# A change to a kernel

A Trainium2 kernel in raw Bass. Each change is traced through the code before it is run; then its result is given, and at the end why.

## The inputs

From the reference program:

~~~python
kernel_name = 'mk_cond_resid_d2_seqx_r8_f7ff6c'
~~~

The reference program's inputs, by name, type and shape:

~~~text
x: float32 [128, 32, 512]
itok_B_78_3631: int32 [128]
itok_B_2_6: int32 [128]
L0_cond_log_dt: float32 [32]
L0_cond_C: float32 [32, 64, 2]
L0_cond_log_A_real: float32 [32, 64]
L0_cond_A_imag: float32 [32, 64]
L0_cond_D: float32 [32]
L1_cond_W_gate: float32 [1376, 512]
L1_cond_W_up: float32 [1376, 512]
L1_cond_W_down: float32 [512, 1376]
L1_cond_A_gate: float32 [1, 16, 16, 512]
L1_cond_B_gate: float32 [1, 16, 1376, 16]
L1_cond_A_up: float32 [1, 16, 16, 512]
L1_cond_B_up: float32 [1, 16, 1376, 16]
L1_cond_A_down: float32 [1, 16, 16, 1376]
L1_cond_B_down: float32 [1, 16, 512, 16]
~~~

## The kernel

This version passes the check below. Parts that the changes do not touch are left out, as marked.

~~~python
from contextlib import ExitStack
import concourse.bass as bass
from concourse import mybir
F32 = mybir.dt.float32
F16 = mybir.dt.float16
I32 = mybir.dt.int32
ALU = mybir.AluOpType
ACT = mybir.ActivationFunctionType
P = 128
NB, NH, NL = 128, 32, 512
NST = 64
FF = 1376
R = 16
NAD = 16
KL = NL // P
FT = (FF + P - 1) // P
FLAST = FF - (FT - 1) * P
FH0 = 6 * P
FH1 = FF - FH0
FHS = [FH0, FH1]
CA, CC = 16, 32
KROW = NL + P
NW = 2 * KL * FF + FT * NL
WD0 = 2 * KL * FF
WCH = WD0 // NH
TB = 8
NT = NB // TB
TOK = TB * NH
Q = TOK // P
assert WD0 % NH == 0 and WCH <= NL
S_X, S_W, S_T, S_ACT, S_T2 = 8.0, 256.0, 4.0, 4.0, 2.0
G_SCALE = S_X * S_W
O_SCALE = S_ACT * S_W
assert S_T * S_W == 0.5 * G_SCALE and S_T2 * S_W == 0.5 * O_SCALE
TWO_PI = 6.283185307179586
TURN = 6.283185
LN2 = 0.6931471805599453
LN2_HI = 0.693145751953125
LN2_LO = LN2 - LN2_HI
MAGIC = 12582912.0
EXP_C = [1 / 5040, 1 / 720, 1 / 120, 1 / 24, 1 / 6, 0.5, 1.0, 1.0]
NLA = 2 * KL * R * NAD // 4
NLB = FF // 2
OFF_B = 4 * NLA
OFF_AD = OFF_B + 8 * NLB
NLD = 4 * FT * R
OFF_BD = OFF_AD + 4 * NLD
def build(nc, xt, wall, lora, par, dvec, length, adapter, out):
    ctx = ExitStack()
    with ctx:
        def sb(name, shape, dt):
            return ctx.enter_context(nc.sbuf_tensor(name, shape, dt))
        def sem(name):
            return ctx.enter_context(nc.semaphore(name))
        krev = nc.dram_tensor("krev", [NH, KROW], F32, kind="Internal").ap()
        a_scr = nc.dram_tensor("a_scr", [NAD, P, 2, 2 * KL * R], F16, kind="Internal").ap()
        b_scr = nc.dram_tensor("b_scr", [NAD, 3, R, 2, FF], F16, kind="Internal").ap()
        ad_scr = nc.dram_tensor("ad_scr", [NAD, P, 2, FT * R], F16, kind="Internal").ap()
        bd_scr = nc.dram_tensor("bd_scr", [NAD, 2, R, 2, NL], F16, kind="Internal").ap()
# ... lines 60 to 90 left out
        adapter_sb = sb("adapter_sb", [1, NB], I32)
        wf = [w_hi[:, :].bitcast(F32), w_lo[:, :].bitcast(F32)]
        NE = CA + CC + 1
        NX = NH * NE
        def tmp(i, n0, shape):
            n = 1
            for s in shape:
                n *= s
            v = wf[i][:, n0:n0 + n]
            if len(shape) == 2:
                v = v.rearrange("p (a b) -> p a b", a=shape[0])
            return v
# ... lines 103 to 117 left out
        lenf = wf[1][:, at1 + 64 + KL * NB + NB:at1 + 64 + KL * NB + 2 * NB]
        at1 += 64 + KL * NB + 2 * NB
        zrow = wf[1][0:NH, at1:at1 + P]
        onehot = wf[1][0:1, at1 + P:at1 + P + CA]
        dval = wf[1][0:1, at1 + P + CA:at1 + P + CA + NH]
        small0 = at1 + P + CA + NH
        s0 = [0]
        def col(n=NH):
            s0[0] += n
            assert small0 + s0[0] <= NW // 2
            return wf[1][:, small0 + s0[0] - n:small0 + s0[0]]
        params = col(5 * NH)
        ex_in = params[:, 0:2 * NH]
        a_im, c_re, c_im = [params[:, i * NH:(i + 1) * NH] for i in (2, 3, 4)]
        ex_k, ex_r, ex_p, ex_o = [col(2 * NH) for _ in range(4)]
        eg_k, eg_r, eg_p, eg_u, eg_o, t_im = [col() for _ in range(6)]
        a_re, d_re, d_im, e_re, e_im, w_re, w_im, den, ct_re, ct_im, u1, u2, coef_p, coef_q = \
            [col() for _ in range(14)]
        ps = ctx.enter_context(nc.psum_tensor("ps", [P, 8, 512], F32))
        s_par = sem("s_par")
        s_x = sem("s_x")
        s_pool = sem("s_pool")
        s_v = sem("s_v")
        s_a = sem("s_a")
        s_k = sem("s_k")
        s_kd = sem("s_kd")
        assert FT % 2 == 1
        HB = 4
        HT = 8
        B_AT = (2, 4)
        AD_AT = 6
        SPLIT_AT = {2: (0, 1), 3: (2,), 4: (3, 4), 5: (5,), 6: (6,), 7: (7, 8), 8: (9,), 9: (10,)}
        BD_AT = (2, 6)
        assert NH // HT * 2 == 8
        s_s = [sem(f"s_s{i}") for i in range(HB)]
        s_r = sem("s_r")
        s_w = [sem(f"s_w{i}") for i in range(HB)]
        s_y = sem("s_y")
        s_ym = sem("s_ym")
        s_x1 = sem("s_x1")
        s_wh = sem("s_wh")
        s_wl = sem("s_wl")
        s_ai = [sem(f"s_ai{i}") for i in range(4)]
        s_ah0 = sem("s_ah0")
        s_al0 = sem("s_al0")
        s_as = sem("s_as")
        s_bi = [sem(f"s_bi{i}") for i in range(2)]
        s_bh = sem("s_bh")
        s_bl = sem("s_bl")
        s_bs = [sem(f"s_bs{i}") for i in range(2)]
        s_adi = sem("s_adi")
# ... lines 169 to 202 left out
        def wait(eng, s, v):
            if not isinstance(v, int) or v > 0:
                eng.wait_ge(s, v)
        block = ctx.enter_context(nc.Block())
        NPAR = 4
        def parts(flat, n):
            return flat[:, 0:2 * n].bitcast(F32), flat[:, 2 * n:3 * n], flat[:, 3 * n:4 * n]
        def piece_a(i):
            return parts(up_lora[:, 2 * FF * i:2 * FF * (i + 1)], NLA)
        def piece_b(blk):
            return parts(up_lora[:, 2 * FF * blk:2 * FF * (blk + 1)], NLB)
        def piece_ad():
            return parts(ad_buf[:].rearrange("p b e k r -> p (b e k r)"), NLD)
        def piece_bd():
            return parts(down_lora[:, :], NL)
        V_STEP = {}
        V_KSB = [0]
        G_STEP = {"exp": 22, "mag": 23, "fac2": 24}
        def vector_part_a(dve, v):
            n = [0]
            def step(ins, name=None):
                n[0] += 1
                ins.then_inc(s_v, 1)
                dve.wait_ge(s_v, n[0])
                if name:
                    V_STEP[name] = n[0]
            def exp_poly(x, k, r, p, o):
                step(v.tensor_scalar(k, x, 1 / LN2, -125.0, ALU.mult, ALU.max))
                step(v.tensor_scalar(k, k, 126.0, MAGIC, ALU.min, ALU.add))
                step(v.tensor_scalar(k, k, MAGIC, None, ALU.subtract))
                step(v.scalar_tensor_tensor(r, k, -LN2_HI, x, ALU.mult, ALU.add))
                step(v.scalar_tensor_tensor(r, k, -LN2_LO, r, ALU.mult, ALU.add))
                step(v.tensor_scalar(p, r, EXP_C[0], None, ALU.mult))
                for c in EXP_C[1:-1]:
                    step(v.scalar_tensor_tensor(p, p, c, r, ALU.add, ALU.mult))
                step(v.tensor_scalar(o.bitcast(I32), k, 127.0, 8388608.0, ALU.add, ALU.mult))
                step(v.scalar_tensor_tensor(o, p, 1.0, o, ALU.add, ALU.mult))
            def bc(x, m):
                return x.unsqueeze(2).to_broadcast([x.shape[0], NH, m])
            dve.wait_ge(s_par, 16 * NPAR)
            exp_poly(ex_in, ex_k, ex_r, ex_p, ex_o)
            dt = ex_o[:, 0:NH]
            step(v.tensor_scalar(a_re, ex_o[:, NH:2 * NH], -1.0, None, ALU.mult))
            step(v.tensor_tensor(d_re, a_re, dt, ALU.mult), "d_re")
            step(v.tensor_tensor(d_im, a_im, dt, ALU.mult))
            step(v.tensor_scalar(t_im, d_im, 1 / TWO_PI, None, ALU.mult))
            dve.wait_ge(s_pool, 13)
            lagb = lags.unsqueeze(1).to_broadcast([P, NH, NE])
            step(v.tensor_tensor(theta, bc(t_im, NE), lagb, ALU.mult))
            step(v.tensor_scalar(turns, theta, MAGIC, None, ALU.add))
            step(v.scalar_tensor_tensor(theta, turns, MAGIC, theta, ALU.subtract, ALU.subtract), "theta")
            top, low = slice(0, NST), slice(NST, 2 * NST)
            step(v.scalar_tensor_tensor(abs_t[:, :, 0:CA + 1], theta[:, :, 0:CA + 1], -1.0, theta[:, :, 0:CA + 1],
                                        ALU.mult, ALU.max), "abs_1")
            step(v.scalar_tensor_tensor(abs_t[top, :, FAC2], theta[top, :, FAC2], -1.0, theta[top, :, FAC2],
                                        ALU.mult, ALU.max), "abs_2")
            step(v.tensor_tensor(u1, a_re, a_re, ALU.mult))
            step(v.tensor_tensor(u2, a_im, a_im, ALU.mult))
            step(v.tensor_tensor(u1, u1, u2, ALU.add))
            step(v.reciprocal(den, u1))
            dve.wait_ge(s_a, 2)
            dve.wait_ge(s_g, G_STEP["exp"])
            step(v.tensor_tensor(e_re, eg_o, cos_t[:, :, STEP], ALU.mult))
            step(v.tensor_tensor(e_im, eg_o, sin_t[:, :, STEP], ALU.mult))
            step(v.tensor_scalar(e_re, e_re, 1.0, None, ALU.subtract))
            step(v.tensor_tensor(u1, e_re, a_re, ALU.mult))
            step(v.tensor_tensor(u2, e_im, a_im, ALU.mult))
            step(v.tensor_tensor(u1, u1, u2, ALU.add))
            step(v.tensor_tensor(w_re, u1, den, ALU.mult))
            step(v.tensor_tensor(u1, e_im, a_re, ALU.mult))
            step(v.tensor_tensor(u2, e_re, a_im, ALU.mult))
            step(v.tensor_tensor(u1, u1, u2, ALU.subtract))
            step(v.tensor_tensor(w_im, u1, den, ALU.mult))
            step(v.tensor_tensor(u1, c_re, w_re, ALU.mult))
            step(v.tensor_tensor(u2, c_im, w_im, ALU.mult))
            step(v.tensor_tensor(ct_re, u1, u2, ALU.subtract))
            step(v.tensor_tensor(u1, c_re, w_im, ALU.mult))
            step(v.tensor_tensor(u2, c_im, w_re, ALU.mult))
            step(v.tensor_tensor(ct_im, u1, u2, ALU.add))
            step(v.tensor_scalar(coef_p[top], ct_re[top], 2.0, None, ALU.mult))
            step(v.tensor_scalar(coef_p[low], ct_im[low], -2.0, None, ALU.mult))
            step(v.tensor_scalar(coef_q[top], ct_im[top], -2.0, None, ALU.mult))
            step(v.tensor_scalar(coef_q[low], ct_re[low], -2.0, None, ALU.mult))
            step(v.tensor_tensor(g1, bc(coef_p, CA), cos_t[:, :, FAC1], ALU.mult))
            step(v.tensor_tensor(g2, bc(coef_q, CA), sin_t[:, :, FAC1], ALU.mult))
            step(v.tensor_tensor(g1, g1, g2, ALU.add))
            dve.wait_ge(s_a, 5)
            step(v.tensor_tensor(g1, g1, mag_t[:, :, FAC1], ALU.mult), "factors")
# ... lines 291 to 300 left out
        def _(dve):
            v = nc.vector
            vector_part_a(dve, v)
            def head(h, j):
                dve.wait_ge(s_y, h + 1)
                v.tensor_tensor(ym[:, j % 2, :], ps[:, j % 2, :], mask.rearrange("p k b -> p (k b)"),
                                ALU.mult).then_inc(s_ym, 1)
                dve.wait_ge(s_wh, h + 1)
                v.scalar_tensor_tensor(w_lo[:, bass.ds(h * WCH, WCH)], wring[:, j % HB, 0:WCH], S_W,
                                       w_hi[:, bass.ds(h * WCH, WCH)], ALU.mult, ALU.subtract).then_inc(s_wl, 1)
                xs = x1[:, :, bass.ds(h, 1), :].rearrange("p k a b -> p k (a b)")
                dve.wait_ge(s_ym, h + 1)
                v.tensor_tensor(xs, xs, ym[:, j % 2, :].rearrange("p (k b) -> p k b", k=KL),
                                ALU.add).then_inc(s_x1, 1)
            def piece_b_lo(g, blk):
                raw, hi, lo = piece_b(blk)
                dve.wait_ge(s_bh, g * 2 + blk + 1)
                v.scalar_tensor_tensor(lo, raw, S_W, hi, ALU.mult, ALU.subtract).then_inc(s_bl, 1)
            def piece_ad_lo(g):
                raw, hi, lo = piece_ad()
                dve.wait_ge(s_adh, g + 1)
                v.scalar_tensor_tensor(lo, raw, S_W, hi, ALU.mult, ALU.subtract).then_inc(s_adl, 1)
            dve.wait_ge(s_x, 16 * (NH // HB))
            with dve.Fori(0, NH // HT) as g:
                for j in range(HT):
                    head(g * HT + j, j)
                    if j in B_AT:
                        piece_b_lo(g, B_AT.index(j))
                    if j == AD_AT:
                        piece_ad_lo(g)
            dve.wait_ge(s_x1, NH)
            def stage_lo(t, par):
                dve.wait_ge(s_xh, t + 1)
                for k in range(KL):
                    v.scalar_tensor_tensor(xstage[:, par, 1, k].rearrange("p b h -> p h b"),
                                           x1[:, k, :, bass.ds(t * TB, TB)], S_X,
                                           xstage[:, par, 0, k].rearrange("p b h -> p h b"),
                                           ALU.mult, ALU.subtract).then_inc(s_xl, 1)
            def lora_pairs(t):
                dve.wait_ge(s_ta, t + 1)
                for b in range(4):
                    rows = slice(32 * b, 32 * b + 32)
                    v.tensor_scalar(sel[rows].rearrange("p (q g) r -> p q (g r)", q=Q),
                                    ps[rows, 7, 0:Q * P].rearrange("p (q n) -> p q n", q=Q)
                                    [:, :, 2 * R * b:2 * R * b + 2 * R],
                                    S_T / G_SCALE, None, ALU.mult).then_inc(s_sel, 1)
                dve.wait_ge(s_sel, (t + 1) * 4)
                v.tensor_copy(val[:, :, 0, :], sel[:]).then_inc(s_val, 1)
                v.tensor_copy(val[:, :, 2, :], sel[:]).then_inc(s_val, 1)
                dve.wait_ge(s_val, t * 3 + 2)
                v.scalar_tensor_tensor(val[:, :, 1, :], sel[:], 1.0, val[:, :, 0, :], ALU.mult,
                                       ALU.subtract).then_inc(s_val, 1)
                dve.wait_ge(s_val, t * 3 + 3)
                wait(dve, s_tp, t)
                for j in range(2):
                    v.tensor_scalar(tt[:, :, j, :], val[:].rearrange("p n e r -> p n (e r)"),
                                    pair_sel[:, j:j + 1], None, ALU.mult).then_inc(s_tt, 1)
            def lora_down(t):
                dve.wait_ge(s_d, (t + 1) * FT)
                wait(dve, s_t2p, t)
                for b in range(4):
                    rows = slice(32 * b, 32 * b + 32)
                    v.tensor_scalar(t2[rows, :, 2 * R * b:2 * R * b + R], ps[rows, 4:6, R * b:R * b + R],
                                    S_T2 / O_SCALE, None, ALU.mult).then_inc(s_t2h, 1)
                dve.wait_ge(s_t2h, (t + 1) * 4)
                for b in range(4):
                    rows = slice(32 * b, 32 * b + 32)
                    v.scalar_tensor_tensor(t2[rows, :, 2 * R * b + R:2 * R * (b + 1)],
                                           ps[rows, 4:6, R * b:R * b + R], S_T2 / O_SCALE,
                                           t2[rows, :, 2 * R * b:2 * R * b + R],
                                           ALU.mult, ALU.subtract).then_inc(s_t2, 1)
            def down_turned(t):
                dve.wait_ge(s_t2p, t + 1)
                wait(dve, s_acc, t)
                v.tensor_copy(t2a[:], ps[:, 6, 0:P].bitcast(F16).rearrange("p (q n) -> p q n", q=Q))\
                    .then_inc(s_t2a, 1)
            def evacuate(t):
                dve.wait_ge(s_acc, t + 1)
                wait(dve, s_out, t * 16)
                v.tensor_scalar(out_sb[:, 1, :], ps[:, 3, :], 1 / O_SCALE, None, ALU.mult).then_inc(s_ev1, 1)
            def block_act(t, par, m):
                n = t * FT + m
                turn = (par + m) % 2
                rows = slice(0, min(P, FF - m * P))
                dve.wait_ge(s_sg, n + 1)
                v.scalar_tensor_tensor(af[rows, turn], ps[rows, turn, TOK:2 * TOK], S_ACT / G_SCALE,
                                       sg[rows, turn], ALU.mult, ALU.mult).then_inc(s_af, 1)
                dve.wait_ge(s_ah, n + 1)
                v.tensor_tensor(act_hl[rows, m, 1], af[rows, turn], act_hl[rows, m, 0],
                                ALU.subtract).then_inc(s_al, 1)
            def piece_bd_lo(i):
                raw, hi, lo = piece_bd()
                dve.wait_ge(s_bdh, i + 1)
                v.scalar_tensor_tensor(lo, raw, S_W, hi, ALU.mult, ALU.subtract).then_inc(s_bdl, 1)
            def down_lo(m):
                dve.wait_ge(s_wh, NH + m + 1)
                v.scalar_tensor_tensor(w_lo[:, WD0 + m * NL:WD0 + (m + 1) * NL], wring[:, m % HB, :], S_W,
                                       w_hi[:, WD0 + m * NL:WD0 + (m + 1) * NL], ALU.mult,
                                       ALU.subtract).then_inc(s_wl, 1)
            def tile(t, par, first, last):
                for m in range(FT):
                    block_act(t, par, m)
                    if first and m in BD_AT:
                        piece_bd_lo(BD_AT.index(m))
                    for d in SPLIT_AT.get(m, ()) if first else ():
                        down_lo(d)
                    if m == 0 and not first:
                        lora_down(t - 1)
                    if m == 1 and not first:
                        down_turned(t - 1)
                    if m == 2 and not first:
                        evacuate(t - 1)
                    if m == 3 and not last:
# ... lines 414 to 427 left out
        def _(act):
            s = nc.scalar
            def piece_a_hi(i):
                raw, hi, _ = piece_a(i)
                act.wait_ge(s_ai[i], 16)
                s.activation(hi, raw, ACT.Copy, scale=S_W).then_inc(s_ah0, 1)
                act.wait_ge(s_ah0, 2 * i + 1)
                s.activation(raw, raw, ACT.Copy, scale=S_W).then_inc(s_ah0, 1)
            def piece_b_hi(g, blk, first):
                raw, hi, _ = piece_b(blk)
                act.wait_ge(s_bi[blk], 16 * (g + 1))
                if not first:
                    act.wait_ge(s_bs[blk], 16 * 3 * g)
                s.activation(hi, raw, ACT.Copy, scale=S_W).then_inc(s_bh, 1)
            def piece_ad_hi(g, first):
                raw, hi, _ = piece_ad()
                act.wait_ge(s_adi, 16 * (g + 1))
                if not first:
                    act.wait_ge(s_ads, 16 * 2 * g)
                s.activation(hi, raw, ACT.Copy, scale=S_W).then_inc(s_adh, 1)
# ... lines 448 to 460 left out
            for i in range(4):
                piece_a_hi(i)
            def head(g, j, first):
                h = g * HT + j
                act.wait_ge(s_s[j % HB], 16 * (2 * g + j // HB + 1))
                if not first:
                    act.wait_ge(s_y, h - 1)
                s.activation(toep[:, j % 2, :], s_ring[:, j % HB, ::-1], ACT.Copy).then_inc(s_r, 1)
                act.wait_ge(s_w[j % HB], 16 * (2 * g + j // HB + 1))
                s.activation(w_hi[:, bass.ds(h * WCH, WCH)], wring[:, j % HB, 0:WCH], ACT.Copy, scale=S_W)\
                    .then_inc(s_wh, 1)
            def heads(g, first):
                for j in range(HT):
                    head(g, j, first and j < 2)
                    if j in B_AT:
                        piece_b_hi(g, B_AT.index(j), first)
                    if j == AD_AT:
                        piece_ad_hi(g, first)
# ... lines 479 to 484 left out
            def stage_hi_first():
                for h0, h1 in ((0, NH - HT), (NH - HT, NH)):
                    act.wait_ge(s_x1, h1)
                    last = s.activation(xstage[:, 0, 0, :, :, h0:h1].rearrange("p k b h -> p k h b"),
                                        x1[:, :, h0:h1, 0:TB], ACT.Copy, scale=S_X)
                last.then_inc(s_xh, 1)
            def stage_hi(t, par):
                wait(act, s_acc, t - 1)
                s.activation(xstage[:, par, 0].rearrange("p k b h -> p k h b"),
                             x1[:, :, :, bass.ds(t * TB, TB)], ACT.Copy, scale=S_X).then_inc(s_xh, 1)
            def pairs_turned(t, par):
                act.wait_ge(s_tp, t + 1)
                wait(act, s_gu, (t - 1) * FT)
                s.activation(t_mov[0:3 * 2 * R, par].rearrange("p g q n -> p (g q n)"),
                             ps[0:3 * 2 * R, 6, 0:2 * P].bitcast(F16), ACT.Copy).then_inc(s_tm, 1)
            def evacuate(t):
                act.wait_ge(s_acc, t + 1)
                wait(act, s_out, t * 16)
                s.activation(out_sb[:, 0, :], ps[:, 2, :], ACT.Copy, scale=1 / O_SCALE).then_inc(s_ev0, 1)
            def block_act(t, par, m):
                n = t * FT + m
                turn = (par + m) % 2
                rows = slice(0, min(P, FF - m * P))
                act.wait_ge(s_gu, n + 1)
                wait(act, s_af, n - 1)
                s.activation(sg[rows, turn], ps[rows, turn, 0:TOK], ACT.Silu, scale=1 / G_SCALE).then_inc(s_sg, 1)
                act.wait_ge(s_af, n + 1)
                wait(act, s_d, n + 1 - FT)
                s.activation(act_hl[rows, m, 0], af[rows, turn], ACT.Copy).then_inc(s_ah, 1)
            def piece_bd_hi(i):
                raw, hi, _ = piece_bd()
                act.wait_ge(s_bdi, 16 * (i + 1))
                wait(act, s_bds, 16 * 4 * i)
                s.activation(hi, raw, ACT.Copy, scale=S_W).then_inc(s_bdh, 1)
            def down_hi(m):
                act.wait_ge(s_w[m % HB], 16 * (NH // HB + m // HB + 1))
                s.activation(w_hi[:, WD0 + m * NL:WD0 + (m + 1) * NL], wring[:, m % HB, :], ACT.Copy,
                             scale=S_W).then_inc(s_wh, 1)
            def tile(t, par, first, last):
                for m in range(FT):
                    block_act(t, par, m)
                    if first and m in BD_AT:
                        piece_bd_hi(BD_AT.index(m))
                    for d in SPLIT_AT.get(m, ()) if first else ():
                        down_hi(d)
                    if m == 2 and not first:
                        evacuate(t - 1)
                    if m == 3 and not last:
                        stage_hi(t + 1, 1 - par)
                    if m == 8 and not last:
                        pairs_turned(t + 1, 1 - par)
            stage_hi_first()
            pairs_turned(0, 0)
            tile(0, 0, True, False)
            with act.Fori(0, (NT - 2) // 2) as g:
                tile(g * 2 + 1, 1, False, False)
                tile(g * 2 + 2, 0, False, False)
            tile(NT - 1, 1, False, True)
            evacuate(NT - 1)
        @block.tensor
        def _(pe):
            mm = nc.tensor.matmul
            pe.wait_ge(s_v, V_STEP["factors"])
            pe.wait_ge(s_g, G_STEP["fac2"])
            for h in range(NH):
                c0 = CC * (h % 16)
                mm(ps[0:CA, 4 + h // 16, c0:c0 + CC], g1[:, h, :], fac2[:, h, :],
                   start=(h % 16 == 0), stop=False, skip_group_check=True)
            for i in range(2):
                last = mm(ps[0:CA, 4 + i, CC - 1::CC], onehot, dval[:, 16 * i:16 * i + 16],
                          start=False, stop=True, skip_group_check=True)
            last.then_inc(s_k, 1)
            def head(h, j, first):
                pe.wait_ge(s_r, h + 1)
                if not first:
                    pe.wait_ge(s_ym, h - 1)
                for lk in range(KL):
                    for mk in range(lk + 1):
                        last = mm(ps[:, j % 2, lk * P:(lk + 1) * P], toep[:, j % 2, (lk - mk) * P:(lk - mk + 1) * P],
                                  x1[:, mk, bass.ds(h, 1), :].rearrange("p a b -> p (a b)"),
                                  start=(mk == 0), stop=(mk == lk))
                last.then_inc(s_y, 1)
            pe.wait_ge(s_x, 16 * (NH // HB))
            for j in range(HB):
                head(j, j, j < 2)
            with pe.Fori(1, NH // HB) as g:
                for j in range(HB):
                    head(g * HB + j, j, False)
            def lora_a(t, par):
                if not (isinstance(t, int) and t == 0):
                    pe.wait_ge(s_xl, (t + 1) * KL)
                pe.wait_ge(s_ga, 16 * TB * (t + 1))
                wait(pe, s_tt, t * 2)
                if isinstance(t, int) and t == 0:
                    pe.wait_ge(s_wl, NH)
                for q in range(Q):
                    for k in range(KL):
                        if isinstance(t, int) and t == 0:
                            pe.wait_ge(s_xl, k + 1)
                        for xe, ae in ((0, 0), (0, 1), (1, 0)):
                            last = mm(ps[:, 7, q * P:(q + 1) * P],
                                      xstage[:, par, xe, k, 4 * q:4 * q + 4, :].rearrange("p b h -> p (b h)"),
                                      a_buf[:, 4 * q:4 * q + 4, ae, k, :],
                                      start=(k == 0 and xe == 0 and ae == 0), stop=(k == KL - 1 and xe == 1))
                last.then_inc(s_ta, 1)
            def turn_pairs(t):
                pe.wait_ge(s_tt, (t + 1) * 2)
                wait(pe, s_t2a, t - 1)
                for g in range(2):
                    for q in range(Q):
                        last = nc.tensor.transpose(ps[0:3 * 2 * R, 6, (g * Q + q) * 64:(g * Q + q) * 64 + 64].bitcast(F16),
                                                   tt[:, q * 2 + g].rearrange("p j n -> p (j n)"), ident[:])
                last.then_inc(s_tp, 1)
            def gate_up(t, par, m, between=None):
                n = t * FT + m
                turn = (par + m) % 2
                f = min(P, FF - m * P)
                wait(pe, s_af, n - 1)
                if m * P == 0:
                    pe.wait_ge(s_gb[0], 16 * TB * (t + 1))
                if m * P == FH0:
                    pe.wait_ge(s_gb[1], 16 * TB * (t + 1))
                half = 1 if m * P >= FH0 else 0
                fo = m * P - half * FH0
                for g in range(2):
                    o = ps[0:f, turn, g * TOK:(g + 1) * TOK]
                    for k in range(KL):
                        c0 = (g * KL + k) * FF + m * P
                        for we, xe in ((0, 0), (0, 1), (1, 0)):
                            w = (w_hi, w_lo)[we]
                            mm(o, w[:, c0:c0 + f], xstage[:, par, xe, k].rearrange("p b h -> p (b h)"),
                               start=(k == 0 and we == 0 and xe == 0), stop=False)
                    if m == 0 and g == 0:
                        if between is not None:
                            between()
                        pe.wait_ge(s_tm, t + 1)
                    for j in range(4):
                        last = mm(ps[0:f, turn, g * TOK + 64 * j:g * TOK + 64 * j + 64],
                                  b_half[half][0:3 * 2 * R, j, g, fo:fo + f],
                                  t_mov[0:3 * 2 * R, par, g, j // 2, 64 * (j % 2):64 * (j % 2) + 64],
                                  start=False, stop=(j == 3))
                last.then_inc(s_gu, 1)
            def down(t, m):
                kf = min(P, FF - m * P)
                pe.wait_ge(s_al, t * FT + m + 1)
                if isinstance(t, int) and t == 0:
                    pe.wait_ge(s_wl, NH + m + 1)
                if m == 0:
                    pe.wait_ge(s_gad, 16 * TB * (t + 1))
                    wait(pe, s_ev0, t)
                    wait(pe, s_ev1, t)
                    wait(pe, s_t2, t * 4)
                for q in range(Q):
                    w = slice(WD0 + m * NL, WD0 + (m + 1) * NL)
                    for ae, we in ((0, 0), (0, 1), (1, 0)):
                        a = act_hl[0:kf, m, ae, q * P:(q + 1) * P]
                        first = m == 0 and ae == 0 and we == 0
                        mm(ps[:, 2 + q, :], a, (w_hi, w_lo)[we][0:kf, w], start=first, stop=False)
                        last = mm(ps[:, 4 + q, 0:4 * R], a, ad_buf[0:kf, 4 * q:4 * q + 4, we, m, :],
                                  start=first, stop=(m == FT - 1 and ae == 1))
                last.then_inc(s_d, 1)
            def turn_down(t):
                pe.wait_ge(s_t2, (t + 1) * 4)
                wait(pe, s_tm, t + 1)
                for q in range(Q):
                    last = nc.tensor.transpose(ps[:, 6, q * 64:q * 64 + 64].bitcast(F16), t2[:, q, :], ident[:])
                last.then_inc(s_t2p, 1)
            def finish(t, par):
                pe.wait_ge(s_t2a, t + 1)
                pe.wait_ge(s_gbd, 16 * TB * (t + 1))
                for q in range(Q):
                    for e in range(2):
                        mm(ps[:, 2 + q, :], t2a[:, q, :], bd_buf[:, q, e, :], start=False, stop=False)
                    for k in range(KL):
                        for e in range(2):
                            last = mm(ps[:, 2 + q, k * P:(k + 1) * P], xstage[:, par, e, k, 4 * q:4 * q + 4, :].rearrange("p b h -> p (b h)"),
                                      ident_x[:], start=False, stop=(k == KL - 1 and e == 1))
                last.then_inc(s_acc, 1)
            def tile(t, par, first, last):
                for m in range(FT):
                    gate_up(t, par, m, (lambda: turn_pairs(0)) if first and m == 0 else None)
                    if not first:
                        if m == 0:
# ... lines 668 to 670 left out
                        if m == 2:
                            finish(t - 1, 1 - par)
                    if m == 6 and not last:
                        lora_a(t + 1, 1 - par)
                    if m == 8 and not last:
                        turn_pairs(t + 1)
                    for d in (DOWN_AT_0 if first else DOWN_AT).get(m, ()):
                        down(t, d)
            DOWN_AT_0 = {8: (0, 1, 2, 3, 4), 9: (5, 6, 7), 10: (8, 9)}
            DOWN_AT = {4: (0, 1, 2), 5: (3, 4), 6: (5,), 7: (6,), 8: (7,), 9: (8,), 10: (9,)}
            lora_a(0, 0)
            tile(0, 0, True, False)
            with pe.Fori(0, (NT - 2) // 2) as g:
                tile(g * 2 + 1, 1, False, False)
                tile(g * 2 + 2, 0, False, False)
            tile(NT - 1, 1, False, True)
            down(NT - 1, FT - 1)
            turn_down(NT - 1)
            finish(NT - 1, 1)
        @block.sync
        def _(sp):
            sp.dma_start(params, par).then_inc(s_par, 16)
            sp.dma_start(dval, dvec.unsqueeze(0)).then_inc(s_par, 16)
            sp.dma_start(leni, length.partition_broadcast(P)).then_inc(s_par, 16)
            sp.dma_start(adapter_sb[:], adapter).then_inc(s_par, 16)
            for i in range(4):
                sp.dma_start(piece_a(i)[0], lora[:, NLA * i:NLA * (i + 1)]).then_inc(s_ai[i], 16)
            for q in range(NH // HB):
                sp.dma_start(x1[:, :, q * HB:(q + 1) * HB, :],
                             xt[:, q].rearrange("p k (h b) -> p k h b", h=HB)).then_inc(s_x, 16)
            for i in range(4):
                sp.wait_ge(s_al0, i + 1)
                for e, src in enumerate(piece_a(i)[1:]):
                    sp.dma_start(a_scr[4 * i:4 * i + 4, :, e, :].rearrange("a p n -> p a n"),
                                 src.rearrange("p (a n) -> p a n", a=4)).then_inc(s_as, 16)
            def indices(t):
                return [sp.value_load(adapter_sb[:, bass.ds(t * TB + j, 1)], min_val=0, max_val=NAD - 1)
                        for j in range(TB)]
            def fetch_a(t, idx):
                wait(sp, s_ta, t)
                for j, a in enumerate(idx):
                    sp.dma_start(a_buf[:, j].rearrange("p e k n -> p e (k n)"),
                                 a_scr[bass.ds(a, 1)].squeeze(0)).then_inc(s_ga, 16)
            def strip_load(h, slot, first):
                if not first:
                    sp.wait_ge(s_r, h - HB + 1)
                sp.dma_start(s_ring[:, slot, :], strip(h)).then_inc(s_s[slot], 16)
            def weight_load(h, slot, first):
                if not first:
                    sp.wait_ge(s_wl, h - HB + 1)
                sp.dma_start(wring[:, slot, 0:WCH], wall[:, bass.ds(h * WCH, WCH)]).then_inc(s_w[slot], 16)
            def strip(h):
                return bass.AP(krev.tensor, h * KROW, [[1, P], [1, NL]])
            def load_b(g, blk, first):
                src = lora[:, bass.ds(g * NLB + OFF_B + 4 * NLB * blk, NLB)]
                if not first:
                    sp.wait_ge(s_bl, g * 2 + blk - 1)
                sp.dma_start(piece_b(blk)[0], src).then_inc(s_bi[blk], 16)
            def store_b(g, blk):
                _, hi, lo = piece_b(blk)
                col = g * NLB
                sp.wait_ge(s_bl, g * 2 + blk + 1)
                for e, src in ((2, lo), (1, hi), (0, hi)):
                    dst = bass.AP(b_scr.tensor, col + (24 * blk + e) * R * 2 * FF,
                                  [[3 * R * 2 * FF, 8], [2 * FF, R], [1, NLB]])
                    sp.dma_start(dst, src).then_inc(s_bs[blk], 16)
            def load_ad(g, first):
                src = lora[:, bass.ds(g * NLD + OFF_AD, NLD)]
                if not first:
                    sp.wait_ge(s_adl, g)
                sp.dma_start(piece_ad()[0], src).then_inc(s_adi, 16)
            def store_ad(g):
                _, hi, lo = piece_ad()
                row = g * (4 * P * 2 * FT * R)
                sp.wait_ge(s_adl, g + 1)
                for e, src in ((1, lo), (0, hi)):
                    dst = bass.AP(ad_scr.tensor, row + e * FT * R, [[2 * FT * R, P], [P * 2 * FT * R, 4], [1, FT * R]])
                    sp.dma_start(dst, src.rearrange("p (a n) -> p a n", a=4)).then_inc(s_ads, 16)
            def heads(g, first):
                for j in range(HT):
                    strip_load(g * HT + j, j % HB, first and j < HB)
                    if not first or j >= HB:
                        weight_load(g * HT + j, j % HB, False)
                    if first and j == HB - 1:
                        fetch_a(0, adapters)
                    if not first:
                        if j in (0, 2):
                            store_b(g - 1, j // 2)
                        if j in (1, 3):
                            load_b(g, j // 2, False)
                        if j == 4:
                            store_ad(g - 1)
                    if j == 5:
                        load_ad(g, first)
            for h in range(HB):
                weight_load(h, h, True)
            sp.wait_ge(s_pool, 1)
            sp.dma_start(krev[:, NL:KROW], zrow).then_inc(s_kd, 16)
            adapters = indices(0)
            sp.wait_ge(s_v, V_KSB[0])
            sp.wait_ge(s_a, 6)
            sp.dma_start(krev[:, 0:NL].rearrange("h (a c) -> a h c", a=CA), ksb[0:CA]).then_inc(s_kd, 16)
            sp.wait_ge(s_as, 16 * 8)
            for blk in range(2):
                load_b(0, blk, True)
            sp.wait_ge(s_kd, 32)
            heads(0, True)
            with sp.Fori(1, NH // HT) as g:
                heads(g, False)
            for blk in range(2):
                store_b(NH // HT - 1, blk)
            for blk in range(2):
                sp.wait_ge(s_bs[blk], 16 * 3 * 4)
            def fetch_b(t, idx, half, prev):
                if prev:
                    sp.wait_ge(s_gu, (t - 1) * FT + (FH0 // P if half == 0 else FT))
                f0 = FH0 * half
                for j, a in enumerate(idx):
                    r0 = 3 * R * (j % 2)
                    sp.dma_start(b_half[half][r0:r0 + 3 * R, j // 2],
                                 b_scr[bass.ds(a, 1), :, :, :, f0:f0 + FHS[half]]
                                 .rearrange("a e r g f -> (a e r) g f")).then_inc(s_gb[half], 16)
            def fetch_ad(t, idx, prev):
                if prev:
                    sp.wait_ge(s_d, t * FT)
                else:
                    sp.wait_ge(s_ads, 16 * 2 * 4)
                for j, a in enumerate(idx):
                    sp.dma_start(ad_buf[:, j].rearrange("p e k n -> p e (k n)"),
                                 ad_scr[bass.ds(a, 1)].squeeze(0)).then_inc(s_gad, 16)
            def fetch_bd(t, idx, prev):
                if prev:
                    sp.wait_ge(s_acc, t)
                else:
                    sp.wait_ge(s_bds, 16 * 4 * 2)
                for j, a in enumerate(idx):
                    r0 = 2 * R * (j % 4)
                    sp.dma_start(bd_buf[r0:r0 + 2 * R, j // 4],
                                 bd_scr[bass.ds(a, 1)].rearrange("a e r g f -> (a e r) g f")).then_inc(s_gbd, 16)
            def load_down(m):
                sp.wait_ge(s_wl, NH + m + 1 - HB)
                sp.dma_start(wring[:, m % HB, :], wall[:, WD0 + m * NL:WD0 + (m + 1) * NL])\
                    .then_inc(s_w[m % HB], 16)
            def store(t):
                sp.wait_ge(s_ev0, t + 1)
                sp.wait_ge(s_ev1, t + 1)
                sp.dma_start(out[bass.ds(t * TOK, TOK), :].rearrange("(q p) n -> p q n", q=Q), out_sb[:])\
                    .then_inc(s_out, 16)
            fetch_b(0, adapters, 0, False)
            store_ad(NH // HT - 1)
            for m in range(HB):
                load_down(m)
            fetch_b(0, adapters, 1, False)
            second = indices(1)
            fetch_a(1, second)
            for m in range(HB, 7):
                load_down(m)
            fetch_ad(0, adapters, False)
            for m in range(7, FT):
                load_down(m)
            fetch_b(1, second, 0, True)
            fetch_bd(0, adapters, False)
            fetch_b(1, second, 1, True)
            fetch_ad(1, second, True)
            fetch_bd(1, second, True)
            with sp.Fori(2, NT) as t:
                idx = indices(t)
                store(t - 2)
                fetch_a(t, idx)
                fetch_b(t, idx, 0, True)
                fetch_b(t, idx, 1, True)
                fetch_ad(t, idx, True)
                fetch_bd(t, idx, True)
            store(NT - 2)
            store(NT - 1)
            sp.wait_ge(s_out, 16 * NT)
        @block.gpsimd
        def _(pool):
            g = nc.gpsimd
            g.memset(zrow, 0.0).then_inc(s_pool, 1)
            g.iota(lags[:, 0:CA], [[-CC, CA]], base=CC * (CA - 1), channel_multiplier=0,
                   allow_small_or_imprecise_dtypes=True).then_inc(s_pool, 1)
            g.iota(lags[:, FAC2], [[-1, CC]], base=CC - 1, channel_multiplier=0,
                   allow_small_or_imprecise_dtypes=True).then_inc(s_pool, 1)
            g.memset(lags[:, STEP:STEP + 1], 1.0).then_inc(s_pool, 1)
            g.iota(ioti.rearrange("p (k b) -> p k b", k=KL), [[P, KL], [0, NB]], base=0, channel_multiplier=1,
                   allow_small_or_imprecise_dtypes=True).then_inc(s_pool, 1)
            g.memset(onehot, 0.0).then_inc(s_pool, 1)
            g.memset(ident[:], 0.0).then_inc(s_pool, 1)
# ... lines 860 to 864 left out
            for m, v in ((ident, 1.0), (ident_x, O_SCALE / S_X)):
                g.affine_select(out=m[:], in_=m[:], compare_op=ALU.not_equal, fill=v, base=0,
                                pattern=[[-1, P]], channel_multiplier=1).then_inc(s_pool, 1)
            g.memset(half_pi[:], TWO_PI / 4).then_inc(s_pool, 1)
            steps = [0]
            def step(ins):
                steps[0] += 1
                ins.then_inc(s_g, 1)
                pool.wait_ge(s_g, steps[0])
# ... lines 874 to 891 left out
            for i in range(4):
                raw, hi, lo = piece_a(i)
                pool.wait_ge(s_ah0, 2 * (i + 1))
                g.tensor_tensor(lo, raw, hi, ALU.subtract).then_inc(s_al0, 1)
            pool.wait_ge(s_y, NH)
            for i in range(2):
# ... lines 898 to 901 left out
                for d in range(2):
                    for e, src in enumerate((hi, lo)):
                        pool.dma_start(bd_scr[8 * i:8 * i + 8, d, :, e, :], src).then_inc(s_bds, 16)
def kernel(x, itok_B_78_3631, itok_B_2_6, L0_cond_log_dt, L0_cond_C, L0_cond_log_A_real, L0_cond_A_imag, L0_cond_D,
           L1_cond_W_gate, L1_cond_W_up, L1_cond_W_down, L1_cond_A_gate, L1_cond_B_gate, L1_cond_A_up,
# ... lines 907 to 910 left out
    def arr(a):
        return np.asarray(a)
    xt = arr(x).transpose(2, 1, 0).reshape(KL, P, NH // 4, 4 * NB).transpose(1, 2, 0, 3)
# ... lines 914 to 932 left out
    par = np.tile(np.concatenate(par, axis=1), (2, 1))
# ... lines 934 to 940 left out
    for name, a in ins.items():
        a = np.ascontiguousarray(a)
        arrays[name] = a
        aps[name] = nc.dram_tensor(name, a.shape, mybir.dt.from_np(a.dtype), kind="ExternalInput").ap()
    y = nc.dram_tensor("y", (NB * NH, NL), F32, kind="ExternalOutput").ap()
# ... lines 946 to 949 left out
~~~

## The check

Each version is built for the chip and then run in the instruction-level simulator with its race detector on. The run must end, and the outputs must be finite and agree with the reference within bounds. A version can fail by a data race, a semaphore race, a deadlock, NaN or inf, wrong values, a read of memory that it has not written, or a refusal by the build. The simulator fills memory that was never written with NaN and refuses most reads of bytes that still belong to an earlier tile.

## Change 1, to the kernel above

~~~diff
--- before.py
+++ after.py
@@ -33,6 +33,8 @@
 O_SCALE = S_ACT * S_W
 assert S_T * S_W == 0.5 * G_SCALE and S_T2 * S_W == 0.5 * O_SCALE
 TWO_PI = 6.283185307179586
+PI_HI = 6.28125
+PI_LO = TWO_PI - PI_HI
 TURN = 6.283185
 LN2 = 0.6931471805599453
 LN2_HI = 0.693145751953125
@@ -136,6 +138,7 @@
         ps = ctx.enter_context(nc.psum_tensor("ps", [P, 8, 512], F32))
         s_par = sem("s_par")
         s_x = sem("s_x")
+        s_x2 = sem("s_x2")
         s_pool = sem("s_pool")
         s_v = sem("s_v")
         s_a = sem("s_a")
@@ -144,6 +147,9 @@
         assert FT % 2 == 1
         HB = 4
         HT = 8
+        X_EARLY = 6
+        X_TURN = X_EARLY * HB // HT
+        assert X_TURN * HT == X_EARLY * HB and NH // HT == X_TURN + 1
         B_AT = (2, 4)
         AD_AT = 6
         SPLIT_AT = {2: (0, 1), 3: (2,), 4: (3, 4), 5: (5,), 6: (6,), 7: (7, 8), 8: (9,), 9: (10,)}
@@ -245,7 +251,11 @@
             step(v.tensor_scalar(a_re, ex_o[:, NH:2 * NH], -1.0, None, ALU.mult))
             step(v.tensor_tensor(d_re, a_re, dt, ALU.mult), "d_re")
             step(v.tensor_tensor(d_im, a_im, dt, ALU.mult))
-            step(v.tensor_scalar(t_im, d_im, 1 / TWO_PI, None, ALU.mult))
+            step(v.tensor_scalar(u1, d_im, 1 / TWO_PI, MAGIC, ALU.mult, ALU.add))
+            step(v.tensor_scalar(u1, u1, MAGIC, None, ALU.subtract))
+            step(v.scalar_tensor_tensor(u2, u1, -PI_HI, d_im, ALU.mult, ALU.add))
+            step(v.scalar_tensor_tensor(u2, u1, -PI_LO, u2, ALU.mult, ALU.add))
+            step(v.tensor_scalar(t_im, u2, 1 / TWO_PI, None, ALU.mult))
             dve.wait_ge(s_pool, 13)
             lagb = lags.unsqueeze(1).to_broadcast([P, NH, NE])
             step(v.tensor_tensor(theta, bc(t_im, NE), lagb, ALU.mult))
@@ -320,14 +330,18 @@
                 raw, hi, lo = piece_ad()
                 dve.wait_ge(s_adh, g + 1)
                 v.scalar_tensor_tensor(lo, raw, S_W, hi, ALU.mult, ALU.subtract).then_inc(s_adl, 1)
-            dve.wait_ge(s_x, 16 * (NH // HB))
-            with dve.Fori(0, NH // HT) as g:
+            def heads(g):
                 for j in range(HT):
                     head(g * HT + j, j)
                     if j in B_AT:
                         piece_b_lo(g, B_AT.index(j))
                     if j == AD_AT:
                         piece_ad_lo(g)
+            dve.wait_ge(s_x, 16 * X_EARLY)
+            with dve.Fori(0, X_TURN) as g:
+                heads(g)
+            dve.wait_ge(s_x2, 16 * (NH // HB - X_EARLY))
+            heads(X_TURN)
             dve.wait_ge(s_x1, NH)
             def stage_lo(t, par):
                 dve.wait_ge(s_xh, t + 1)
@@ -564,10 +578,14 @@
                                   x1[:, mk, bass.ds(h, 1), :].rearrange("p a b -> p (a b)"),
                                   start=(mk == 0), stop=(mk == lk))
                 last.then_inc(s_y, 1)
-            pe.wait_ge(s_x, 16 * (NH // HB))
+            pe.wait_ge(s_x, 16 * X_EARLY)
             for j in range(HB):
                 head(j, j, j < 2)
-            with pe.Fori(1, NH // HB) as g:
+            with pe.Fori(1, X_EARLY) as g:
+                for j in range(HB):
+                    head(g * HB + j, j, False)
+            pe.wait_ge(s_x2, 16 * (NH // HB - X_EARLY))
+            with pe.Fori(X_EARLY, NH // HB) as g:
                 for j in range(HB):
                     head(g * HB + j, j, False)
             def lora_a(t, par):
@@ -695,14 +713,11 @@
             sp.dma_start(adapter_sb[:], adapter).then_inc(s_par, 16)
             for i in range(4):
                 sp.dma_start(piece_a(i)[0], lora[:, NLA * i:NLA * (i + 1)]).then_inc(s_ai[i], 16)
-            for q in range(NH // HB):
+            def x_load(q, s):
                 sp.dma_start(x1[:, :, q * HB:(q + 1) * HB, :],
-                             xt[:, q].rearrange("p k (h b) -> p k h b", h=HB)).then_inc(s_x, 16)
-            for i in range(4):
-                sp.wait_ge(s_al0, i + 1)
-                for e, src in enumerate(piece_a(i)[1:]):
-                    sp.dma_start(a_scr[4 * i:4 * i + 4, :, e, :].rearrange("a p n -> p a n"),
-                                 src.rearrange("p (a n) -> p a n", a=4)).then_inc(s_as, 16)
+                             xt[:, q].rearrange("p k (h b) -> p k h b", h=HB)).then_inc(s, 16)
+            for q in range(X_EARLY):
+                x_load(q, s_x)
             def indices(t):
                 return [sp.value_load(adapter_sb[:, bass.ds(t * TB + j, 1)], min_val=0, max_val=NAD - 1)
                         for j in range(TB)]
@@ -746,13 +761,24 @@
                 for e, src in ((1, lo), (0, hi)):
                     dst = bass.AP(ad_scr.tensor, row + e * FT * R, [[2 * FT * R, P], [P * 2 * FT * R, 4], [1, FT * R]])
                     sp.dma_start(dst, src.rearrange("p (a n) -> p a n", a=4)).then_inc(s_ads, 16)
+            def store_a():
+                for i in range(4):
+                    sp.wait_ge(s_al0, i + 1)
+                    for e, src in enumerate(piece_a(i)[1:]):
+                        sp.dma_start(a_scr[4 * i:4 * i + 4, :, e, :].rearrange("a p n -> p a n"),
+                                     src.rearrange("p (a n) -> p a n", a=4)).then_inc(s_as, 16)
+                sp.wait_ge(s_as, 16 * 8)
+                for blk in range(2):
+                    load_b(0, blk, True)
             def heads(g, first):
                 for j in range(HT):
                     strip_load(g * HT + j, j % HB, first and j < HB)
                     if not first or j >= HB:
                         weight_load(g * HT + j, j % HB, False)
                     if first and j == HB - 1:
-                        fetch_a(0, adapters)
+                        for q in range(X_EARLY, NH // HB):
+                            x_load(q, s_x2)
+                        store_a()
                     if not first:
                         if j in (0, 2):
                             store_b(g - 1, j // 2)
@@ -770,11 +796,9 @@
             sp.wait_ge(s_v, V_KSB[0])
             sp.wait_ge(s_a, 6)
             sp.dma_start(krev[:, 0:NL].rearrange("h (a c) -> a h c", a=CA), ksb[0:CA]).then_inc(s_kd, 16)
-            sp.wait_ge(s_as, 16 * 8)
-            for blk in range(2):
-                load_b(0, blk, True)
             sp.wait_ge(s_kd, 32)
             heads(0, True)
+            fetch_a(0, adapters)
             with sp.Fori(1, NH // HT) as g:
                 heads(g, False)
             for blk in range(2):
~~~

### Trace

1. The diff, in order.
 - PI_HI and PI_LO are added as constants.
 - Semaphore `s_x2` is added.
 - X_EARLY = 6 and X_TURN = 3 are added, with asserts.
 - In `vector_part_a`, one `t_im` step becomes five, through `u1` and `u2`.
 - The vector head loop is split into `Fori(0, X_TURN)` and a static `heads(X_TURN)`, with a second x wait between.
 - The tensor head loop is split at g = 6.
 - Sync's x loads are split between `s_x` (q 0..5) and `s_x2` (q 6, 7).
 - The a_scr stores, the `s_as` wait and `load_b(0, ..)` move into `store_a`, called in `heads(0, True)` at j = 3.
 - `fetch_a(0, adapters)` moves to after `heads(0, True)`.

2. Asserts and counts. X_TURN = 6*4//8 = 3. Then 3*8 = 24 = 6*4, and NH//HT = 4 = 3+1, so both asserts hold. `s_x` gets 6 increments of 16, which is 96, and both waiters ask for 16*6 = 96. `s_x2` gets 2 increments, 32, and the waits ask for 16*(8-6) = 32. Each wait asks for the full total of its semaphore, so an early DMA increment of a later transfer cannot stand in for an earlier one. The Trainium skill's DMA page says that only the full count means the data has landed.

3. Do the new arithmetic steps give the same angle?
 - The first step makes u1 = d_im/2pi + MAGIC, and the second subtracts MAGIC. That leaves n, the rounded turn count.
 - Then u2 = n*(-6.28125) + d_im, and u2 = n*(-0.0019353) + u2, so u2 is d_im - 2pi*n.
 - The last step gives t_im = u2/2pi, which is the old t_im minus the integer n.
 - t_im is next multiplied by `lags`. The printed lags are 32*(15-i) from the first iota, 31-i from the second and 1.0 for STEP, all integers. n*lag is therefore a whole number of turns.
 - The steps making `turns` and `theta` remove whole turns, so the fraction is unchanged apart from smaller rounding error. 6.28125 = 201/32 is short, so its product with a small n is exact.
 - The sign stays: the operand order (in0 op0 scalar) op1 in1 matches `r = k*(-LN2_HI) + x` in exp_poly.

4. Are u1 and u2 free there, and legal? Both come from `col()`, NH wide on 128 partitions, the same shape as d_im and t_im. The next printed user is `step(v.tensor_tensor(u1, a_re, a_re, ALU.mult))`, which rewrites u1; u2 is rewritten in the next line. The first new step writes u1 before any read, and the third writes u2 before the fourth reads it. Same-engine read-after-write needs a semaphore on this engine, and every new line goes through `step`, whose `dve.wait_ge(s_v, n[0])` supplies it.

5. Four more increments shift all later s_v values. PE waits on `V_STEP["factors"]` and sync on `V_KSB[0]`, with V_STEP filled from n[0]. The d_re number lies before the insertion. Waits on s_v by ACT and Pool are in lines left out; the names "theta", "abs_1" and "abs_2" are recorded for such waits, and no printed number is hard-coded for s_v (G_STEP counts s_g only, and Pool gains no step). V_KSB's assignment is in an omitted part.

6. Vector loops. The Fori runs g = 0, 1, 2: h = 0..23. The static call has g = 3: h = 24..31. For h = 24, j = 0: waits s_y >= 25, s_wh >= 25, s_ym >= 25, with ym slot 0 and wring slot 0. For h = 31: s_y >= 32, slot 1, wring slot 3. piece_b_lo(3, 1) waits s_bh >= 8 and piece_ad_lo(3) waits s_adh >= 4. These equal what the old fourth trip used. `bass.ds(h, 1)` with a plain integer is already used by PE's first four heads. xs for h = 24 needs x load q = 6, which covers x1 columns 24..27; the s_x2 wait precedes it.

7. Tensor loops. Static h = 0..3, then g = 1..5 gives h = 4..23, then g = 6, 7 gives h = 24..31. The last early head, 23, lies in q = 5, covered by s_x >= 96. Head 24 follows `pe.wait_ge(s_x2, 32)`. `s_ym >= h-1` continues: at h = 24 it asks for 23. Banks stay j % 2, and each Fori body has four heads, so parity holds.

8. Does anyone else read x1 columns 24..31 too early? ACT's `stage_hi_first` waits s_x1 >= 24 for columns 0:24 and s_x1 >= 32 for the rest. The vector increments beyond 24 follow its s_x2 wait. PE's reads in `head` are per-h. Closed by those waits.

9. Removed block: sync formerly waited for s_al0 1..4 and s_as >= 128 before the krev work. Which buffers now live longer? piece_a(0..3) in up_lora, eight FF-sized units in four pieces. Heads can now start on ACT while a_scr stores still read pieces 2 and 3.
 - The printed `head` functions, `strip_load` and `weight_load` write toep, w_hi, w_lo, ym, x1, ps, wring and s_ring. `tmp` views come from w_hi and w_lo only.
 - The first rewriters of up_lora are load_b(0, 0) and (0, 1), placed after `sp.wait_ge(s_as, 16 * 8)`. Later b_half fetches come after the s_bs waits. up_lora's declaration is in lines 60 to 90, left out, but its 8*FF columns match the b_half shape rather than head scratch.

10. Was the moved s_as wait guarding fetch_a? fetch_a(0) reads a_scr. It now runs after heads(0, True), which contains store_a and its s_as >= 128 wait. All eight stores have landed first.

11. Deadlock question: can heads stall before store_a frees them?
 - Sync issues strips 0..3 with no s_r wait (`first and j < HB`), and at j = 3 performs x loads 6 and 7, then waits s_al0 1..4.
 - Pool raises s_al0 after s_ah0 2..8, which ACT raises in piece_a_hi before its heads, from s_ai loads issued at sync's start. Pool's earlier steps depend on the parameter work, which sync has already awaited through V_KSB and s_a.
 - ACT stalls at j = 2 in piece_b_hi for s_bi[0] >= 16, and vector stalls on s_bh >= 1. Sync supplies load_b(0, 0) without needing any head to finish. No cycle.

12. Next trips of sync. j = 4: strip waits s_r >= 1 and weight waits s_wl >= 1, met by head 0, since PE has x columns 0..23. j = 5: s_r >= 2, s_wl >= 2, then load_ad(0), before ACT needs s_adi at j = 6. j = 7: s_r >= 4, s_wl >= 4; piece_b_lo(0, 0) sits after head 2 and is fed. Then fetch_a(0) is issued with no wait, and g = 1 follows. j = 0 there has store_b(0, 0) wanting s_bl >= 1, already reachable.

13. Does a later fetch_a hurt? s_ga gains 16*8 = 128 once, and lora_a(0) asks for 128 after all heads. fetch_a(1) waits s_ta >= 1, so the counts do not mix. a_buf's first printed reader is lora_a. `adapters` is assigned before heads(0, True) and was already kept for fetch_b.

14. Definition order: x_load, fetch_a, load_b and store_a are all defined before `heads(0, True)` is called. One more semaphore against the chip's 256 is a small growth.

15. Weighing. No fault was met. The riskiest new access is the late x load into x1 columns 24..31 beside running heads, closed by the s_x2 >= 32 waits on both PE and vector; next is the overlap of a_scr stores with heads, closed by the s_as wait before load_b. The remaining doubt lies in omitted s_v waits and buffer declarations. The forecast is a pass.

Verdict before the run: it passes the check (chance of passing: 90 in 100).

### Result

The version failed with a data race.

~~~text
RaceCondition: Single-core race (core 0)
READ(adapter_sb) without proper synchronization with prior op WRITE(adapter_sb) that updates s_par to 64, but this READ only waited on s_par >= 0. The prior op is SDMA packets on HWDGE queue of SP (qSPDynamicHW) engines 0 (#3 on engine 0).
Prior Instruction I-4377 :  SP DMACopy out=[dt.int32@adapter_sb_set:[[128, 1], [1, 128]]] in=[dt.int32@adapter_set:[[128, 1], [1, 128]]] queue=qSPDynamicHW mode=Copy oob_is_err=True cce_op=AluOpType.bypass single_packet=False ant_dge_precooked=True  update:S[s_par]+=16
Current Instruction I-4395 :  SP TensorLoad out=[R[SP_tmp_load_adapter_sb_4394]] in=[dt.int32@adapter_sb_set:[[128, 1], [1, 1]]] 
~~~

## Trying a fix

The message sets a READ of `adapter_sb`, SP's TensorLoad I-4395, against the DMA I-4377, which brings `s_par` to 64; the READ waited only for `s_par >= 0`. That DMA is the fourth `s_par` load of 16. The TensorLoad comes from `adapters = indices(0)`, which stands before SP's waits on `s_v` and `s_a`; `s_pool >= 1` covers only the `zrow` memset. Issuing the load on SP does not make its data land. The change moved the `s_al0` waits from before `indices(0)` into `store_a`. They likely ordered the load indirectly, through left-out Pool lines and the vector's `s_par` wait. A repair can make SP await all four parameter loads before its first `value_load`. A direct wait there needs no other engine and also covers every later `indices` call.

~~~diff
--- before.py
+++ after.py
@@ -793,4 +793,5 @@
             sp.wait_ge(s_pool, 1)
             sp.dma_start(krev[:, NL:KROW], zrow).then_inc(s_kd, 16)
+            sp.wait_ge(s_par, 16 * NPAR)
             adapters = indices(0)
             sp.wait_ge(s_v, V_KSB[0])
~~~

With `NPAR = 4` the wait asks for 64, the full total of `s_par`, so `adapter_sb` has landed before any `value_load`. SP has already issued all four loads, so no deadlock can come of it, and no count changes. The remaining risk is another access that leaned on the moved `s_al0` waits, such as the early weight loads or `w_hi` scratch in left-out lines; the waits on `s_v`, `s_a` and `s_kd` probably cover the scratch. Chance of passing: 85 in 100.

The patched version passed the check.

The pass confirms that the read of `adapter_sb` lacked only the order on its load, and the patch cures that. If `V_KSB[0]`, which is set in a left-out line, is above 0, the wait adds no order further down, since every increment of `s_v` follows the vector's wait for 64. Placing `indices(0)` after that `s_v` wait should then also serve, but it was not run. The indirect order through left-out Pool lines stays a guess, and the patched version was not run on a chip.

## Why change 1 failed

The message faults a read that no wait orders after the DMA which writes its bytes. The Trainium skill's DMA page gives the rule behind it: only the full completion count says that data has landed. The version before passed, and the `s_al0` waits are the only waits that the change took from in front of the index read, so they gave it that order; the path, likely by way of Pool and the vector, runs through left-out lines. By that rule a chip is exposed too: a stale id could choose the wrong adapter's rows. Whether the load would in fact be late there was not tried.

The trace in hindsight. Step 9 went wrong. It named the removed waits on `s_al0` and `s_as` but asked only which buffers live longer and, with step 10, what `fetch_a` needs. It also put both waits "before the krev work": only the `s_al0` waits stood there, while `sp.wait_ge(s_as, 16 * 8)` came after both krev writes and after `indices(0)`. It did not go through the sync instructions that used to stand behind the `s_al0` waits, among them `adapters = indices(0)`.

Step 11 said sync had awaited the parameter work "through V_KSB and s_a". That is right for the heads, but those lines stand after `indices(0)` and do not protect the index read. Step 13 noted, truly, that `adapters` is assigned before `heads(0, True)` and never asked what orders the bytes it loads. Step 15's forecast of a pass was wrong, and its list of risky accesses left out the index read.

The printed sync block was enough to find the fault: it has no wait on `s_par`, and the one wait left before `indices(0)` follows a memset. The counts in steps 2, 6 and 7 hold.

To carry over. When a block with waits moves later on a queue, take every instruction that now runs ahead of it, register loads from SBUF included, and find what still orders each one after the accesses it depends on. A wait can have covered data that its own block never touched.
